# A change to a kernel

A Trainium2 kernel in raw Bass. Each change is traced through the code before it is run; then its result is given, and at the end why.

## The inputs

From the reference program:

~~~python
kernel_name = 'mk_lm_tower_d4_tok_ids512_r4_7ccc0a'
~~~

The reference program's inputs, by name, type and shape:

~~~text
x: int32 [8, 512]
L0_tok_conv_w: float32 [128, 8000, 3]
L0_attn_W_q: float32 [128, 128]
L0_attn_W_k: float32 [128, 128]
L0_attn_W_v: float32 [512, 128]
L0_attn_W_out: float32 [128, 512]
L0_ffn_gfc1_w: float32 [128, 128]
L0_ffn_gfc1_b: float32 [128]
L0_ffn_gfc2_w: float32 [8, 128]
L0_ffn_gfc2_b: float32 [8]
L0_ffn_W1: float32 [512, 128]
L0_ffn_b1: float32 [512]
L0_ffn_W2: float32 [128, 512]
L0_ffn_b2: float32 [128]
L0_ffn_ln_g: float32 [128]
L0_ffn_ln_b: float32 [128]
L0_ffn_tv_W1: float32 [8, 512, 128]
L0_ffn_tv_b1: float32 [8, 512]
L0_ffn_tv_W2: float32 [8, 128, 512]
L0_ffn_tv_b2: float32 [8, 128]
L0_ffn_tv_ln_g: float32 [8, 128]
L0_ffn_tv_ln_b: float32 [8, 128]
L1_attn_W_Q: float32 [128, 128]
L1_attn_W_K: float32 [128, 128]
L1_attn_W_V: float32 [128, 128]
L1_attn_W_G: float32 [128, 128]
L1_attn_W_O: float32 [128, 128]
L1_attn_gn_weight: float32 [128]
L1_attn_gn_bias: float32 [128]
L1_ffn_gate_weight: float32 [1, 128, 8]
L1_ffn_experts: float32 [8, 128, 128]
L2_attn_Wx: float32 [128, 64]
L2_attn_Wt: float32 [128, 64]
L2_attn_bt: float32 [64]
L2_attn_Wa: float32 [64, 1]
L2_attn_ba: float32 [1]
L2_ffn_router_w: float32 [8, 128]
L2_ffn_w_gate: float32 [8, 128, 256]
L2_ffn_w_up: float32 [8, 128, 256]
L2_ffn_w_down: float32 [8, 256, 128]
L3_attn_W: float32 [384, 128]
L3_attn_b: float32 [384]
L3_ffn_gate_w: float32 [64, 128]
L3_ffn_w1: float32 [64, 128, 64]
L3_ffn_w3: float32 [64, 128, 64]
L3_ffn_w2: float32 [64, 64, 128]
L3_ffn_sw1: float32 [128, 128]
L3_ffn_sw3: float32 [128, 128]
L3_ffn_sw2: float32 [128, 128]
~~~

## The kernel

This version passes the check below. Parts that the changes do not touch are left out, as marked.

~~~python
import numpy as np
import concourse.bass as bass
from concourse import mybir
from contextlib import ExitStack
F32 = mybir.dt.float32
I32 = mybir.dt.int32
U32 = mybir.dt.uint32
ALU = mybir.AluOpType
ACT = mybir.ActivationFunctionType
AX = mybir.AxisListType
P = 128
B, T, D = 8, 512, 128
NC_ = T // P
NT = B * NC_
# ... lines 15 to 17 left out
VOCAB, TAPS = 8000, 3
PAIRS = B // 2
LN_EPS = 1e-5
CE, CH, CAP = 64, 64, 256
ROUTE_SCALE = 2.5
class Layer(ExitStack):
    def __init__(self, nc):
        super().__init__()
        self.nc, self.sems = nc, []
    def semaphore(self, name):
        self.sems.append(self.nc.alloc_semaphore(name))
        return self.sems[-1]
    def sb(self, name, shape, dtype=F32):
        return self.enter_context(self.nc.sbuf_tensor(name, shape, dtype))
    def end(self):
        self.close()
        self.nc.clear_and_free_semaphores(self.sems)
        self.nc.all_engine_barrier()
class Signal:
    def __init__(self, ctx, nc, name, per=0):
        self.sem = ctx.semaphore(name)
        self.per = per
    def at(self, i, k):
        return i * self.per + k
def shape_constants():
    p = np.arange(P)
    t = np.arange(T)
    head = p // DH
    decay = np.log(1.0 - 2.0 ** (-5.0 - head.astype(np.float64)))
    shift = (p[:, None] + 1 == p[None, :])
    edge = (p[:, None] == P - 1) & (p[None, :] == 0)
    out = {
        "ident": np.eye(P),
        "prev": shift, "prev_edge": edge,
        "next": shift.T, "next_edge": edge.T,
        "causal": p[:, None] <= p[None, :],
        "same_head": head[:, None] == head[None, :],
        "head_col": head[:, None] == np.arange(NH)[None, :],
        "pair_mask": head[:, None] % 2 == (p // DV)[None, :],
        "parity": head[:, None] % 2 == np.arange(2)[None, :],
        "ones": np.ones((P, T)),
        "decay_q0": np.where(head[:, None] % 2 == 0, np.exp(decay[:, None] * t) / np.sqrt(float(DH)), 0.0),
        "decay_q1": np.where(head[:, None] % 2 == 1, np.exp(decay[:, None] * t) / np.sqrt(float(DH)), 0.0),
        "center": np.eye(P) - (head[:, None] == head[None, :]) / float(DH),
        "decay_k": np.exp(-decay[:, None] * t),
    }
    return {k: np.ascontiguousarray(v, dtype=np.float32) for k, v in out.items()}
class Memory:
    def __init__(self, ctx, nc, dram):
# ... lines 67 to 73 stand in the diff
    def sb(self, name, shape, dtype=F32):
        return self.ctx.enter_context(self.nc.sbuf_tensor(name, shape, dtype))
    def place(self, layer, name, at):
        self.w[name] = at
        self.loaded[name] = layer.semaphore(f"placed_{name}")
        return at, self.loaded[name], self.dram[name]
    def load(self, layer, name):
        src = self.dram[name]
        self.load_log.append(name)
        t = layer.enter_context(self.nc.sbuf_tensor(f"w_{name}_{len(self.load_log)}", list(src.shape), src.dtype))
        s = layer.semaphore(f"loaded_{name}_{len(self.load_log)}")
        self.w[name] = t
        self.loaded[name] = s
        return t, s, src
def part(view, c):
    return view[c].rearrange("p o d -> p (o d)") if isinstance(view, list) else view[:, c, :]
class Norm:
    def __init__(self, ctx, nc, m, tag, slots=(0, 1), tiles=NC_):
        self.nc, self.m, self.tiles = nc, m, tiles
        self.slots = slots
        n = len(slots)
        self.step = Signal(ctx, nc, tag + "_norm_step", 2 * n)
        self.var = Signal(ctx, nc, tag + "_norm_var", n)
        self.root = Signal(ctx, nc, tag + "_norm_root", n)
        self.ready = Signal(ctx, nc, tag + "_norm_ready", n)
    def vector_stats(self, dve, i, src):
        nc, m = self.nc, self.m
        for k, s in enumerate(self.slots):
            for c in range(self.tiles):
                last = nc.vector.bn_stats(m.nstat[s][:, c, :], part(src[k], c))
            last.then_inc(self.step.sem, 1)
    def vector_aggr(self, dve, i):
        nc, m, n = self.nc, self.m, len(self.slots)
        for k, s in enumerate(self.slots):
            dve.wait_ge(self.step.sem, self.step.at(i, k + 1))
            nc.vector.memset(m.fence[:, s:s + 1], 0.0)
            for c in range(self.tiles):
                last = nc.vector.bn_aggr(m.nmv[s][:, c, :], m.nstat[s][:, c, :])
            last.then_inc(self.step.sem, 1)
        for k, s in enumerate(self.slots):
            dve.wait_ge(self.step.sem, self.step.at(i, n + k + 1))
            nc.vector.tensor_scalar(m.nrstd[s][:, 0:self.tiles], m.nmv[s][:, 0:self.tiles, 1], LN_EPS, None, ALU.add).then_inc(self.var.sem, 1)
    def vector_scale(self, dve, i, src, out):
        nc, m = self.nc, self.m
        for k, s in enumerate(self.slots):
            dve.wait_ge(self.root.sem, self.root.at(i, k + 1))
            for c in range(self.tiles):
                last = nc.vector.tensor_scalar(out[k][:, c, :], part(src[k], c), m.nmv[s][:, c, 0:1],
                                               m.nrstd[s][:, c:c + 1], ALU.subtract, ALU.mult)
            last.then_inc(self.ready.sem, 1)
    def pair(self, i):
# ... lines 125 to 134 left out
def conv_attention_and_modulated_ffn(ctx, nc, m):
    S = range(2)
# ... lines 137 to 146 left out
    ids = m.sb("ids", [P, NT], I32)
# ... lines 148 to 150 left out
    rows = m.big[:, 0:NT * TAPS * D].rearrange("p (n k) -> p n k", n=NT)
# ... lines 152 to 158 left out
    ST = [m.ST[s][:, 0, 0:NS * P] for s in S]
    QP = lambda i, s: m.KM[s][:, 2 * (i % 2):2 * (i % 2) + 2, :].rearrange("p b t -> p (b t)")
    OT = [m.KM[s][:, 4:8, :] for s in S]
    A = [m.big[:, k * 4 * T:(k + 1) * 4 * T].rearrange("p (u c a t) -> p u c a t", u=4, c=2, a=2) for k in range(2)]
    v_even = ctx.sb("la_v", [P, 2, NC_, NH * DV])
    V = lambda i, s: m.big[:, (16 + 4 * s) * T:(20 + 4 * s) * T].rearrange("p (c n) -> p c n", c=NC_) if i % 2 else v_even[:, s, :, :]
# ... lines 165 to 171 left out
    UNITS = [(s, pair, half) for s in S for pair in range(NP) for half in range(2)]
# ... lines 173 to 190 left out
    HH = [m.big[:, (16 + 4 * s) * T:(20 + 4 * s) * T].rearrange("p (g n) -> p g n", g=G4) for s in S]
# ... lines 192 to 208 left out
    with nc.Block() as block:
        @block.sync
        def _(sp):
# ... lines 212 to 214 left out
            sp.dma_start(m.queues[0:CE * CAP, :].rearrange("(n p r) d -> p n (r d)", p=P, r=4),
                         m.zeros[:, :].rearrange("p (o x) -> p o x", o=1).broadcast_to([P, CE * CAP // T, T])).then_inc(m.queues_zero, 16)
# ... lines 217 to 229 left out
        def _(pool):
            pool.dma_start(ids[:, :], m.dram["ids"]).then_inc(ids_in.sem, 16)
            pool.wait_ge(ids_in.sem, 16)
            for n in range(NT):
# ... lines 234 to 246 left out
            for i in range(PAIRS):
                hs = norm.pair(i)
# ... lines 249 to 255 left out
        def _(dve):
# ... lines 257 to 262 left out
            def normed(i):
# ... lines 264 to 266 left out
                norm.vector(dve, i, norm.pair(i), XN)
# ... lines 268 to 304 left out
            def masks(i, us):
                for u in us:
                    s, pair, half = UNITS[u]
                    dve.wait_ge(sc_ps.sem, sc_ps.at(i, u + 1))
                    grp = 2 * s + pair
# ... lines 310 to 316 left out
            def residual(i):
                hs = norm.pair(i)
# ... lines 319 to 321 left out
            def gate_stats(i):
                dve.wait_ge(h_sb.sem, h_sb.at(i, 2))
                norm_g.vector_stats(dve, i, norm.pair(i))
                norm_g.vector_aggr(dve, i)
            def gate_norm(i):
                if i:
                    dve.wait_ge(gh_sb.sem, gh_sb.at(i - 1, 2))
                norm_g.vector_scale(dve, i, norm.pair(i), XG)
# ... lines 330 to 358 left out
            def inputs(i):
# ... lines 360 to 366 left out
                hs, res = norm.pair(i), RES(i)
# ... lines 368 to 377 left out
            def output(i):
                res = RES(i)
                for s in S:
# ... lines 381 to 383 left out
                    if i == 2 and s == 0:
                        dve.wait_ge(mh_sb.sem, mh_sb.at(0, 2))
                        norm_r.vector_stats(dve, 0, norm_r.pair(0))
                        norm_r.vector_aggr(dve, 0)
                    if i == 3 and s == 0:
                        dve.wait_ge(mh_sb.sem, mh_sb.at(2, 2))
                        norm_r.vector_scale(dve, 0, norm_r.pair(0), XN)
# ... lines 391 to 393 left out
            def scaled(i):
                hs, res = norm.pair(i), RES(i)
# ... lines 396 to 473 left out
        def _(act):
# ... lines 475 to 501 left out
            def outputs(i, s, pair):
                act.wait_ge(av_ps.sem, av_ps.at(i, 2 * s + pair + 1))
                if i:
                    act.wait_ge(y_ps.sem, y_ps.at(i - 1, s + 1))
                for x in range(2):
                    last = nc.scalar.copy(OT[s][:, 2 * pair + x, :], OB[x][:, :])
# ... lines 508 to 557 left out
        def _(pe):
# ... lines 559 to 616 left out
            def scores(i, us):
                for u in us:
                    s, pair, half = UNITS[u]
# ... lines 620 to 626 left out
                    for c in range(2):
                        for x in range(2):
                            r = 32 * (2 * pair + x)
# ... lines 630 to 633 left out
            def attend(i, s, pair):
                pe.wait_ge(a_sb.sem, a_sb.at(i, 8 * s + 4 * pair + 4))
                pe.wait_ge(st_sb.sem, st_sb.at(i, 4 + s + 1))
                if s == 0 and pair == 0:
                    if i:
                        pe.wait_ge(h_sb.sem, h_sb.at(i - 1, 2))
                else:
                    pe.wait_ge(ot_sb.sem, ot_sb.at(i, 2 * s + pair))
                for x in range(2):
                    g = 2 * pair + x
                    for c in range(NC_):
                        for par in range(2):
                            hd = 2 * g + par
                            nc.tensor.matmul(OB[x][DV * par:DV * par + DV, c * P:(c + 1) * P], V(i, s)[:, c, hd * DV:(hd + 1) * DV],
                                             A[(2 * s + pair) % 2][:, 2 * x + c // 2, c % 2, par, :], start=c == 0, stop=c == 0, skip_group_check=True)
                for c in range(1, NC_):
                    for x in range(2):
                        r = 32 * (2 * pair + x)
# ... lines 652 to 830 left out
def retention_and_balanced_experts(ctx, nc, m):
    S = range(2)
# ... lines 833 to 839 left out
    A = [m.big[:, s * 8 * T:(s + 1) * 8 * T].rearrange("p (u c a t) -> p u c a t", u=8, c=2, a=2) for s in S]
    VP = [[m.big[:, (16 + 2 * s + par) * T:(17 + 2 * s + par) * T].rearrange("p (c n) -> p c n", c=NC_) for par in range(2)] for s in S]
    V = [m.big[:, (20 + s) * T:(21 + s) * T].rearrange("p (c n) -> p c n", c=NC_) for s in S]
    Y, SQ = [m.big[:, (22 + s) * T:(23 + s) * T] for s in S], [m.ST[s][:, 1, :] for s in S]
    ST = [m.ST[s][:, 0, :] for s in S]
# ... lines 845 to 854 left out
    sq_sb, y_sb, var_ps, var_sb, root, rstd, wide_ps = (sig("sq_sb", 2), sig("y_sb", 2), sig("var_ps", 2), sig("var_sb", 2), sig("root", 1),
# ... lines 856 to 860 left out
    UNITS = [(s, half, pair) for s in S for half in range(2) for pair in range(2)]
    score_bank = lambda u, x: m.bank[2 * (u % 2) + x]
    N8 = NC_ * NH
    E, M, ITERS, HALVES = 8, T // 8, 8, 2
# ... lines 865 to 891 left out
    o = NT * (D + 1)
    KU0, QU0 = m.big[:, o:o + T], m.big[:, o + PAIRS * T:o + PAIRS * T + T]
    weight = lambda n, e: WT[n // TILES][:, n % NC_ * HE + n // NC_ % HB * E + e:n % NC_ * HE + n // NC_ % HB * E + e + 1]
    by_cb = lambda h: G8[h][:, :].rearrange("p (c b e) -> p c b e", c=NC_, b=HB)
    with nc.Block() as block:
# ... lines 897 to 927 left out
        def _(dve):
# ... lines 929 to 944 left out
            def masks(i, us):
                for u in us:
                    s, half, pair = UNITS[u]
                    dve.wait_ge(sc_ps.sem, sc_ps.at(i, u + 1))
                    for x in range(2):
                        nc.vector.tensor_tensor(A[s][:, 2 * (2 * pair + x) + half, :, :, :].rearrange("p c a t -> p (c a) t"),
# ... lines 951 to 953 left out
            def gate_norm(i):
# ... lines 955 to 957 left out
                norm_b.vector(dve, i, norm.pair(i), XB)
# ... lines 959 to 1030 left out
            for i in range(PAIRS):
                hs = norm.pair(i)
                if i + 1 < PAIRS:
                    masks(i, range(len(UNITS)))
                    norm.vector(dve, i, norm.pair(i + 1), XN)
# ... lines 1036 to 1062 left out
                for s in S:
                    dve.wait_ge(wide_ps.sem, wide_ps.at(i, s + 1))
                    nc.vector.tensor_tensor(Y[s], Y[s], OB[s][:, :], ALU.mult).then_inc(gn_sb.sem, 1)
                for s in S:
                    dve.wait_ge(gn_sb.sem, gn_sb.at(i, s + 1))
                    nc.vector.tensor_tensor(Y[s], Y[s], G[s], ALU.add).then_inc(sum_sb.sem, 1)
                if i + 1 == PAIRS:
                    ranked(0, 5)
                for s in S:
                    dve.wait_ge(th_sb.sem, th_sb.at(i, s + 1))
                    nc.vector.scalar_tensor_tensor(TH[s], TH[s], 1.0, Y[s], ALU.add, ALU.mult).then_inc(z_sb.sem, 1)
# ... lines 1074 to 1093 left out
            for k in range(ITERS):
                for part in range(6):
# ... lines 1096 to 1098 left out
                    elif part == 1:
                        dve.wait_ge(out_sb.sem, out_sb.at(2 * NC_ - 1, 1))
                        norm_a.vector_stats(dve, 0, norm.pair(0))
                    elif part == 4:
                        norm_a.vector_aggr(dve, 0)
            for r in range(M // 8):
                ranked(1, r)
                if r == 1:
                    norm_a.vector_scale(dve, 0, norm.pair(0), XN)
# ... lines 1108 to 1119 left out
        def _(act):
# ... lines 1121 to 1158 left out
            for i in range(PAIRS):
                for s in S:
                    act.wait_ge(av_ps.sem, av_ps.at(i, s + 1))
                    nc.scalar.activation(SQ[s], OB[s][:, :], ACT.Square).then_inc(sq_sb.sem, 1)
                    nc.scalar.activation(Y[s], OB[s][:, :], ACT.Copy, scale=w["gn"][:, 0:1]).then_inc(y_sb.sem, 1)
# ... lines 1164 to 1169 left out
                for s in S:
                    act.wait_ge(sum_sb.sem, sum_sb.at(i, s + 1))
                    nc.scalar.activation(TH[s], Y[s], ACT.Tanh, scale=0.5).then_inc(th_sb.sem, 1)
# ... lines 1173 to 1191 left out
        def _(pe):
# ... lines 1193 to 1234 left out
            def scores(i, us):
                for u in us:
                    s, half, pair = UNITS[u]
# ... lines 1238 to 1242 left out
                    for c in range(2):
                        for x in range(2):
                            r = 32 * (2 * pair + x)
# ... lines 1246 to 1268 left out
            def variances(i):
                for s in S:
                    pe.wait_ge(sq_sb.sem, sq_sb.at(i, s + 1))
                    pe.wait_ge(y_sb.sem, y_sb.at(i, s + 1))
# ... lines 1273 to 1413 left out
    def __init__(self, ctx, nc, m, tag, rows, E, per=1):
# ... lines 1415 to 1440 left out
def attention_and_experts(ctx, nc, m):
    S = range(2)
# ... lines 1443 to 1452 left out
    XA = m.big[:, 0:NT * (D + 1)].rearrange("p (n d) -> p n d", d=D + 1)
    o = NT * (D + 1)
    KU = m.big[:, o:o + PAIRS * T]
    QU = m.big[:, o + PAIRS * T:o + 2 * PAIRS * T]
# ... lines 1457 to 1470 left out
    E, H = 8, 256
# ... lines 1472 to 1511 left out
    XC = [m.big[:, B * B * D + B * D + s * T:B * B * D + B * D + (s + 1) * T].rearrange("p (c d) -> p c d", c=NC_) for s in S]
    XCT = [m.t512c[1][:, s, :] for s in S]
    BQ, BK = (m.big[:, B * B * D + k * B * D:B * B * D + (k + 1) * B * D] for k in (2, 3))
# ... lines 1515 to 1518 left out
    with nc.Block() as block:
# ... lines 1520 to 1541 left out
        def _(dve):
# ... lines 1543 to 1630 left out
            def project(i, step):
                if step == 0:
                    norm.vector_stats(dve, i - 1, norm.pair(i))
                    norm.vector_aggr(dve, i - 1)
                if step == 2:
# ... lines 1636 to 1638 left out
                    norm.vector_scale(dve, i - 1, norm.pair(i), XN)
# ... lines 1640 to 1867 left out
def batch_attention(ctx, nc, m):
    S = range(2)
# ... lines 1870 to 1874 left out
    PR = [m.big[:, l * L * D:(l + 1) * L * D] for l in range(L)]
    o = L * L * D
    V = [m.big[:, o + n * L * D:o + (n + 1) * L * D] for n in range(2)]
    QT, KT = m.big[:, o + 2 * L * D:o + 3 * L * D], m.big[:, o + 3 * L * D:o + 4 * L * D]
# ... lines 1879 to 1892 left out
    MX = [m.big[:, s * T:(s + 1) * T].rearrange("p (c d) -> p c d", c=NC_) for s in S]
# ... lines 1894 to 1903 left out
    with nc.Block() as block:
# ... lines 1905 to 1914 left out
        def _(dve):
            def add(c):
                for half in S:
# ... lines 1918 to 1920 left out
                    if c == NC_ - 1 and half == 0:
                        dve.wait_ge(h_sb.sem, h_sb.at(c, 1))
                        norm_m.vector(dve, 0, norm_m.pair(0), MX)
# ... lines 1924 to 2000 left out
        def _(pe):
# ... lines 2002 to 2020 left out
                    if c:
                        pe.wait_ge(q_sb.sem, q_sb.at(c - 1, s + 1))
                    for k in range(NC_):
                        nc.tensor.matmul(VP[s][:, k * P:(k + 1) * P], (XT[s] if c else XC[s])[:, k * P:(k + 1) * P], w["b_w"][:, 2 * D:3 * D],
                                         start=k == 0, stop=False, skip_group_check=True)
                    last = nc.tensor.matmul(VP[s][:, :].rearrange("p (l d) -> p l d", d=D), w["first_row"][:, :],
                                            w["b_b"][:, :].rearrange("p (o d) -> p o d", o=1).broadcast_to([P, NC_, D]), start=False, stop=True,
                                            skip_group_check=True)
                    last.then_inc(v_ps.sem, 1)
            for c in range(NC_):
                for half in S:
                    if c:
                        pe.wait_ge(qk.sem, made(c, 4 * half + 4))
                    if c and half == 0:
                        pe.wait_ge(sh_sb.sem, sh_sb.at(c - 1, 1))
                    for b in S:
                        o = 24 - 16 * half - 8 * b
                        for g in range(4):
                            last = nc.tensor.matmul(SP[32 * g:32 * g + 32, :], w["head_win"][:, o:o + 32],
                                                    QK[4 * half + g].rearrange("p (a b t) -> p a b t", b=2, t=P)[:, :, b, :],
                                                    start=half == 0 and b == 0, stop=half == 1 and b == 1)
                    last.then_inc(sc_ps.sem, 1)
                pe.wait_ge(sh_sb.sem, sh_sb.at(c, 1))
                if c:
                    pe.wait_ge(st.sem, st.at(c - 1, 2))
                for a in range(4):
                    last = nc.tensor.transpose(SPT[:, :].rearrange("p (l a y) -> p a l y", l=L, a=4)[:, a, :, :], SH[:, a * P:(a + 1) * P], w["ident"][:, :])
                last.then_inc(sct_ps.sem, 1)
                if c == 0:
                    values(0)
                if c + 1 < NC_:
                    project(c + 1)
                for half in S:
                    pe.wait_ge(pv.sem, pv.at(c, 4 * half + 4))
                    if c:
                        pe.wait_ge(h_sb.sem, h_sb.at(c - 1, half + 1))
                    every = m.big[:, 4 * half * L * D:4 * (half + 1) * L * D].rearrange("p (l m d) -> p l m d", l=4, m=L)
                    for k in range(L):
                        last = nc.tensor.matmul(OUT[half][:, :].rearrange("p (l d) -> p l d", d=D), w["ident"][:, :], every[:, :, k, :],
                                                start=k == 0, stop=k == L - 1)
                    last.then_inc(sum_ps.sem, 1)
            for s in S:
                pe.wait_ge(norm_m.ready.sem, s + 1)
                for k in range(NC_):
                    last = nc.tensor.transpose(TURN[s][:, k * P:(k + 1) * P], MX[s][:, k, :], w["ident"][:, :])
                last.then_inc(mt_ps.sem, 1)
def capacity_mixture(ctx, nc, m):
    S = range(2)
    w = m.w
# ... lines 2070 to 2076 stand in the diff
    late = [(n, *m.load(ctx, n)) for n in ("iota", "earlier", "spare", "sw1", "sw3", "sw2")]
    sig = named("cr_")
    R8 = 2 * NC_
    R9 = R8 + 1
    XNA = m.big[:, 0:NT * D].rearrange("p (n d) -> p n d", d=D)
    GX = [m.XT, m.t512a]
    area = [m.KM[s][:, :, :].rearrange("p a t -> p (a t)") for s in S]
    ne = lambda v: v.rearrange("p (n e) -> p n e", e=CE)
    en = lambda v: v.rearrange("p (e n) -> p e n", n=R9)
    SC = [area[0][:, p * T:(p + 1) * T] for p in S]
    OH = [ne(area[0][:, (2 + k) * T:(3 + k) * T]) for k in S]
    M, INCL, KEEP = (area[1][:, n * CE * R9:(n + 1) * CE * R9] for n in range(3))
    v8 = ctx.sb("cr_v8", [P, R8, 8])
    i8 = ctx.sb("cr_i8", [P, R8, 8], U32)
    ids, pos, val, slot, alt, part_of = (ctx.sb("cr_" + n, [P, 2, R8]) for n in ("ids", "pos", "val", "slot", "alt", "part"))
    sidx = ctx.sb("cr_sidx", [P, PAIRS, 2 * R8], I32)
    vsum = ctx.sb("cr_vsum", [P, R8])
    norms = [Norm(ctx, nc, m, f"cr{p}", slots=(2 * p, 2 * p + 1)) for p in S]
    B_STEPS, C_STEPS = 8, 12
    gx_ps, gx_sb, lg_ps, sc_sb = sig("xt_ps", 2), sig("xt_sb", 2), sig("lg_ps", 1), sig("sc_sb", 1)
    bst, cst, cu_sb, pos_ps, idx_sb, kept = sig("bst", B_STEPS), sig("cst", C_STEPS), sig("cu_sb", 1), sig("pos_ps", 1), sig("idx_sb", 1), sig("kept", 1)
    scattered, keep_in = sig("scattered", 0), sig("keep_in", 0)
    nth = lambda i: i // 2 - (i % 2 == 0)
    TB = lambda i, s: m.bank[2 * (i % 2) + s]
    LG, COUNT = (lambda i: m.bank[4 + i % 2]), (lambda i: m.bank[6 + i % 2])
    tiles = lambda i, s: XNA[:, (2 * i + s) * NC_:(2 * i + s + 1) * NC_, :]
    sig = named("cs_")
    SG = [m.t512b[s][:, :] for s in S]
    SHARED_G = lambda i, s: (TB(i, 0), LG(i))[s]
    SHARED_U = lambda i, s: (TB(i, 1), COUNT(i))[s]
# ... lines 2107 to 2113 stand in the diff
    XT = lambda u: m.XT[u % 2]
    TH = lambda u: m.t512a[u % 2][:, u // 2 % 2 * CAP:(u // 2 % 2 + 1) * CAP]
    AA = lambda u: m.t512b[u % 2][:, u // 2 % 2 * CAP:(u // 2 % 2 + 1) * CAP]
    x_in = [sig(f"x_in{u}", 16) for u in range(SLOTS)]
    y_out = [sig(f"y_out{u}", 16) for u in range(SLOTS)]
# ... lines 2119 to 2127 stand in the diff
    BACK = [m.KM[b // 2 % 2][:, 4 * (b % 2):4 * (b % 2) + 2, :].rearrange("p k (c d) -> p k c d", c=NC_) for b in range(4)]
    got = [[sig(f"got{b}_{k}") for k in range(2)] for b in range(B)]
    summed, first, stored = sig("summed"), sig("first"), sig("stored")
    with nc.Block() as block:
        @block.sync
        def _(sp):
            for _, t, sem, src in late:
                sp.dma_start(t[:, :], src).then_inc(sem, 16)
            sp.dma_start(w13[:, :, :].rearrange("p e n -> p (e n)"), m.dram["w13"]).then_inc(w13_in, 16)
            sp.dma_start(w2.rearrange("p q n -> p (q n)"), m.dram["w2_pairs"]).then_inc(w2_in, 16)
            sp.wait_ge(scattered.sem, 16 * 2 * NT)
            for u in range(UN):
                if u >= SLOTS:
                    sp.wait_ge(x_free.sem, u - SLOTS + 1)
                sp.dma_start(nd(X(u)), rows(m.queues, u)).then_inc(x_in[u % SLOTS].sem, 16)
            for b in range(B):
                sp.wait_ge(summed.sem, b + 1)
                sp.dma_start(m.out[b, :, :].rearrange("(c p) d -> p c d", p=P), m.h[:, b * NC_:(b + 1) * NC_, :]).then_inc(stored.sem, 16)
            sp.wait_ge(stored.sem, 16 * B)
        @block.gpsimd
        def _(pool):
            def scatter(i):
                if i:
                    pool.wait_ge(norms[i % 2].ready.sem, norms[i % 2].ready.at(nth(i), 2))
                pool.wait_ge(idx_sb.sem, i + 1)
                for s in S:
                    for c in range(NC_):
                        if i == 0 and s == 0 and c == NC_ - 1:
                            root(3)
                        for k in range(2):
                            q = k * R8 + s * NC_ + c
                            pool.indirect_dma_start(
                                out=m.queues, out_offset=bass.IndirectOffsetOnAxis(ap=sidx[:, i, q:q + 1].bitcast(U32), axis=0),
                                in_=tiles(i, s)[:, c, :], in_offset=None).then_inc(scattered.sem, 16)
            root = lambda i: norms[i % 2].gpsimd(pool, nth(i))
            nc.gpsimd.memset(KEEP, 1.0).then_inc(keep_in.sem, 1)
            pool.wait_ge(keep_in.sem, 1)
            nc.gpsimd.memset(en(KEEP)[:, :, 0:1], 0.0).then_inc(keep_in.sem, 1)
            root(1)
            pool.wait_ge(m.queues_zero, 16)
            root(2)
            for i in range(PAIRS):
                scatter(i)
            for u in range(UN):
                pool.wait_ge(y_sb.sem, u + 1)
                pool.dma_start(rows(m.results, u), nd(Y(u))).then_inc(y_out[u % SLOTS].sem, 16)
            for u in range(SLOTS):
                pool.wait_ge(y_out[u].sem, 16 * UN // SLOTS)
            pool.wait_ge(kept.sem, 2 * PAIRS)
# ... lines 2177 to 2186 left out
        def _(dve):
            def stats(i):
                norms[i % 2].vector_stats(dve, nth(i), norms[i % 2].pair(i))
                norms[i % 2].vector_aggr(dve, nth(i))
            def scale(i):
                norms[i % 2].vector_scale(dve, nth(i), norms[i % 2].pair(i), [tiles(i, s) for s in S])
            def choose(i):
# ... lines 2194 to 2199 left out
                over = lambda v: v.rearrange("p (n o) -> p n o", o=1).broadcast_to([P, R8, CE])
                iota = w["iota"][:, :].rearrange("p (o e) -> p o e", o=1).broadcast_to([P, R8, CE])
# ... lines 2202 to 2221 left out
            def place(i):
# ... lines 2223 to 2235 left out
                link(nc.vector.scalar_tensor_tensor(slot[:, :, :], ids[:, :, :], float(CAP), pos[:, :, :], ALU.mult, ALU.add))
                link(nc.vector.tensor_scalar(val[:, :, :], pos[:, :, :], float(CAP), None, ALU.is_lt))
# ... lines 2238 to 2248 left out
                nc.vector.tensor_copy(idx[:, i, :], place_of[:, i, :]).then_inc(kept.sem, 1)
                dve.wait_ge(idx_sb.sem, i + 1)
            def shared_products(i):
                for s in S:
                    dve.wait_ge(sg_sb.sem, sg_sb.at(i, s + 1))
                    nc.vector.tensor_tensor(SG[s], SG[s], SHARED_G(i, s)[:, :], ALU.mult).then_inc(s1_sb.sem, 1)
                for s in S:
                    dve.wait_ge(s1_sb.sem, s1_sb.at(i, s + 1))
                    dve.wait_ge(su_ps.sem, su_ps.at(i, s + 1))
                    nc.vector.tensor_tensor(SG[s], SG[s], SHARED_U(i, s)[:, :], ALU.mult).then_inc(s2_sb.sem, 1)
            def shared_sum(i):
                for s in S:
                    dve.wait_ge(sy_ps.sem, sy_ps.at(i, s + 1))
                    h = m.h[:, (2 * i + s) * NC_:(2 * i + s + 1) * NC_, :]
                    nc.vector.tensor_tensor(h, SHARED_Y(i, s)[:, :].rearrange("p (c d) -> p c d", c=NC_), h, ALU.add).then_inc(sh_sb.sem, 1)
            def routed_sum(b):
                for k in range(2):
                    dve.wait_ge(got[b][k].sem, 16 * NC_)
                    for c in range(NC_):
                        q = k * R8 + b % 2 * NC_ + c
                        h = m.h[:, b * NC_ + c, :]
                        last = nc.vector.scalar_tensor_tensor(h, BACK[b % 4][:, k, c, :], share[:, b // 2, q:q + 1], h, ALU.mult, ALU.add)
                    last.then_inc((summed if k else first).sem, 1)
                    if k == 0:
                        dve.wait_ge(first.sem, b + 1)
            stats(1)
            dve.wait_ge(m.loaded["iota"], 16)
            dve.wait_ge(keep_in.sem, 2)
            choose(0)
            scale(1)
            stats(2)
            dve.wait_ge(m.loaded["spare"], 16)
            place(0)
            shared_products(0)
            scale(2)
            stats(3)
            shared_sum(0)
            choose(1)
            scale(3)
            place(1)
            for i in range(2, PAIRS):
                choose(i)
                shared_products(i - 1)
                place(i)
                shared_sum(i - 1)
            shared_products(PAIRS - 1)
            shared_sum(PAIRS - 1)
            def last_part(u):
# ... lines 2297 to 2303 stand in the diff
                dve.wait_ge(a_sb.sem, u + 1)
                if u >= DEEP:
                    dve.wait_ge(y_ps.sem, u - DEEP + 1)
                nc.vector.tensor_tensor(AA(u), TH(u), GU(u)[:, CAP:2 * CAP], ALU.mult).then_inc(aa_sb.sem, 1)
                if u >= 2:
                    last_part(u - 2)
            last_part(UN - 2)
            last_part(UN - 1)
            dve.wait_ge(sh_sb.sem, sh_sb.at(PAIRS - 1, 2))
            for b in range(B):
                routed_sum(b)
        @block.scalar
        def _(act):
            def scores(i):
                for s in S if i else ():
                    act.wait_ge(gx_ps.sem, gx_ps.at(i - 1, s + 1))
                    if i >= 2:
                        act.wait_ge(su_ps.sem, su_ps.at(i - 2, s + 1))
                    nc.scalar.copy(GX[i % 2][s][:, :], TB(i, s)[:, :]).then_inc(gx_sb.sem, 1)
                act.wait_ge(lg_ps.sem, i + 1)
                if i >= 2:
                    act.wait_ge(cu_sb.sem, i - 1)
                nc.scalar.activation(SC[i % 2], LG(i)[:, :], ACT.Sigmoid).then_inc(sc_sb.sem, 1)
            def shared_gate(i):
                for s in S:
                    act.wait_ge(sg_ps.sem, sg_ps.at(i, s + 1))
                    if i:
                        act.wait_ge(sy_ps.sem, sy_ps.at(i - 1, s + 1))
                    nc.scalar.activation(SG[s], SHARED_G(i, s)[:, :], ACT.Sigmoid).then_inc(sg_sb.sem, 1)
            scores(0)
            scores(1)
            for i in range(PAIRS):
                shared_gate(i)
                if i + 2 < PAIRS:
                    scores(i + 2)
            act.wait_ge(su_ps.sem, su_ps.at(PAIRS - 1, 2))
            for u in range(UN + 1):
                if u < UN:
                    act.wait_ge(xt_ps.sem, u + 1)
                    if u >= ROOM:
                        act.wait_ge(gu_ps.sem, u - ROOM + 1)
                    nc.scalar.copy(XT(u)[:, :], XP(u)[:, :]).then_inc(xt_sb.sem, 1)
                if u >= 1:
                    v = u - 1
                    act.wait_ge(gu_ps.sem, v + 1)
                    if v >= DEEP:
                        act.wait_ge(aa_sb.sem, v - DEEP + 1)
                    nc.scalar.activation(TH(v), GU(v)[:, 0:CAP], ACT.Tanh, scale=0.5).then_inc(th_sb.sem, 1)
        @block.tensor
        def _(pe):
            def gate(i):
# ... lines 2355 to 2361 left out
                for s in S:
                    if i:
                        pe.wait_ge(gx_sb.sem, gx_sb.at(i - 1, s + 1))
                    for c in range(NC_):
                        n = s * NC_ + c
                        last = nc.tensor.matmul(LG(i)[:, n * CE:(n + 1) * CE], GX[i % 2][s][:, c * P:(c + 1) * P], w["c_gate"][:, :], start=True, stop=True)
# ... lines 2368 to 2373 left out
                nc.tensor.matmul(into, w["earlier"][:, :], en(M)[:, :, 1:R9].rearrange("p e n -> p n e"), start=True, stop=False)
                nc.tensor.matmul(into, w["ones"][:, 0:P], en(INCL)[:, :, 0:R8].rearrange("p e n -> p n e"), start=False, stop=True).then_inc(pos_ps.sem, 1)
            def shared_hidden(i):
                for s in S:
                    if s == 0:
                        if i:
                            pe.wait_ge(gx_sb.sem, gx_sb.at(i - 1, 2))
                    else:
                        pe.wait_ge(sc_sb.sem, i + 1)
                    nc.tensor.matmul(SHARED_G(i, s)[:, :], w["sw1"][:, :], GX[i % 2][s][:, :], start=True, stop=True).then_inc(sg_ps.sem, 1)
                for s in S:
                    if s == 1:
                        pe.wait_ge(cst.sem, cst.at(i, 2))
                    nc.tensor.matmul(SHARED_U(i, s)[:, :], w["sw3"][:, :], GX[i % 2][s][:, :], start=True, stop=True).then_inc(su_ps.sem, 1)
            def shared_out(i):
                for s in S:
                    pe.wait_ge(s2_sb.sem, s2_sb.at(i, s + 1))
                    for c in range(NC_):
                        last = nc.tensor.matmul(SHARED_Y(i, s)[:, c * P:(c + 1) * P], SG[s][:, c * P:(c + 1) * P], w["sw2"][:, :], start=True, stop=True)
                    last.then_inc(sy_ps.sem, 1)
            pe.wait_ge(m.loaded["c_gate"], 16)
            gate(0)
            pe.wait_ge(m.loaded["earlier"], 16)
            count(0)
            gate(1)
            for name in ("sw1", "sw3", "sw2"):
                pe.wait_ge(m.loaded[name], 16)
            shared_hidden(0)
            shared_out(0)
            gate(2)
            count(1)
            for i in range(1, PAIRS - 1):
                shared_hidden(i)
                count(i + 1)
                shared_out(i)
                if i + 2 < PAIRS:
                    gate(i + 2)
            shared_hidden(PAIRS - 1)
            shared_out(PAIRS - 1)
            pe.wait_ge(sh_sb.sem, sh_sb.at(PAIRS - 1, 2))
            pe.wait_ge(w13_in, 16)
            pe.wait_ge(w2_in, 16)
            for u in range(UN + 3):
                if u < UN:
                    pe.wait_ge(x_in[u % SLOTS].sem, 16 * (u // SLOTS + 1))
                    if u >= ROOM:
                        pe.wait_ge(xt_sb.sem, u - ROOM + 1)
                    for n in range(2 * QC):
                        last = nc.tensor.transpose(XP(u)[:, n * P:(n + 1) * P], X(u)[:, n * P:(n + 1) * P], w["ident"][:, :])
                    last.then_inc(xt_ps.sem, 1)
# ... lines 2424 to 2431 stand in the diff
                                                    XT(v)[:, a * CAP:(a + 1) * CAP], start=True, stop=True)
                            if k == a == 0:
                                last.then_inc(x_free.sem, 1)
                    last.then_inc(gu_ps.sem, 1)
                if u >= 3:
                    v = u - 3
                    pe.wait_ge(aa_sb.sem, v + 1)
# ... lines 2439 to 2445 stand in the diff
    m.nstat = [m.sb(f"nstat{s}", [P, NC_, 6]) for s in range(4)]
    m.nmv = [m.sb(f"nmv{s}", [P, NC_, 2]) for s in range(4)]
    m.nrstd = [m.sb(f"nrstd{s}", [P, NC_]) for s in range(4)]
    m.fence = m.sb("fence", [P, 4])
    m.pool_fence = m.sb("pool_fence", [P, 2])
    m.minus_half = m.sb("minus_half", [P, 64])
    m.XN = [m.sb(f"XN{s}", [P, NC_, D]) for s in range(2)]
    m.XT = [m.sb(f"XT{s}", [P, T]) for s in range(2)]
    m.t512a = [m.sb(f"t512a{s}", [P, T]) for s in range(2)]
    m.t512b = [m.sb(f"t512b{s}", [P, T]) for s in range(2)]
    m.t512c = [m.sb(f"t512c{s}", [P, 2, T]) for s in range(2)]
    m.KM = [m.sb(f"KM{s}", [P, NH, T]) for s in range(2)]
    m.A = [m.big[:, s * 4 * T:(s + 1) * 4 * T].rearrange("p (a c t) -> p a c t", a=4, c=NC_) for s in range(2)]
    o = 8 * T
    m.V = [m.big[:, o + s * 4 * T:o + (s + 1) * 4 * T].rearrange("p (c n) -> p c n", c=NC_) for s in range(2)]
    o = 16 * T
    m.OT = [m.big[:, o + s * 4 * T:o + (s + 1) * 4 * T].rearrange("p (g n) -> p g n", g=NC_) for s in range(2)]
    m.XNA = m.big[:, 0:8 * T].rearrange("p (n d) -> p n d", d=D)
    m.XTA = m.big[:, 8 * T:16 * T]
    m.KTOK = [m.sb(f"KTOK{s}", [P, 3, D]) for s in range(2)]
    m.ST = [m.sb(f"ST{s}", [P, 3, T]) for s in range(2)]
def build(nc, dram, out, upto=None):
    whole = Layer(nc)
    with whole:
        m = Memory(whole, nc, dram)
        workspace(m)
        m.out = out
        m.queues = nc.dram_tensor("queues", (CE * CAP + 2 * NT * P, D), F32).ap()
        m.results = nc.dram_tensor("results", (CE * CAP, D), F32).ap()
        m.zeros = m.sb("zeros", [P, T])
        m.queues_zero = whole.semaphore("queues_zero")
        m.early = ["ones", "causal", "same_head", "head_col", "wq", "wk", "wv", "wout"]
        with nc.Block() as block:
            @block.gpsimd
            def _(pool):
                nc.gpsimd.memset(m.minus_half[:, :], -0.5)
                nc.gpsimd.memset(m.zeros[:, :], 0.0)
                nc.gpsimd.memset(m.h_more[:, NT:NT + 2 * NC_, :], 0.0)
        for layer in LAYERS[:upto]:
            own = Layer(nc)
            layer(own, nc, m)
            own.end()
        if upto is not None:
            stored = whole.semaphore("stored")
            with nc.Block() as block:
                @block.sync
                def _(sp):
                    sp.dma_start(out.rearrange("b (c p) d -> p (b c) d", p=P), m.h[:, :, :]).then_inc(stored, 16)
                    sp.wait_ge(stored, 16)
LAYERS = [conv_attention_and_modulated_ffn, retention_and_balanced_experts, attention_and_experts,
          batch_attention, capacity_mixture]
def laid_out(inputs):
    a = {k: np.asarray(v) for k, v in inputs.items()}
    row = lambda x: np.ascontiguousarray(x)
    out = dict(shape_constants())
    out["ids"] = row(a["x"].reshape(NT, P).T)
    out["table"] = row(a["L0_tok_conv_w"].transpose(1, 2, 0).reshape(VOCAB, TAPS * D))
# ... lines 2503 to 2505 left out
    out["wout"] = row(a["L0_attn_W_out"].T.reshape(NC_, P, D).transpose(1, 0, 2).reshape(P, NC_ * D))
    E, R = 8, 16
    rep = lambda x: row(np.repeat(x, R, axis=-1))
    spread = lambda x: row(np.concatenate([x[:, None, :], np.zeros((E, R - 1, x.shape[1]), x.dtype)], axis=1).reshape(P, -1))
    out["gfc1"] = row(a["L0_ffn_gfc1_w"].T)
    out["gfc1_b"] = row(a["L0_ffn_gfc1_b"].reshape(P, 1))
    out["gfc2_rep"] = rep(a["L0_ffn_gfc2_w"].T)
    out["gfc2_b"] = rep(a["L0_ffn_gfc2_b"]).reshape(P, 1)
    out["task_b1"] = spread(a["L0_ffn_tv_b1"])
    out["b1"] = row(a["L0_ffn_b1"].reshape(4, P).T)
    tb2 = spread(a["L0_ffn_tv_b2"])
    tb2[1] = a["L0_ffn_b2"]
    out["task_b2"] = tb2
    zeros = np.zeros((P - 1 - E, 2 * D), np.float32)
    out["ln_rows"] = row(np.concatenate([
        np.concatenate([a["L0_ffn_ln_g"], a["L0_ffn_ln_b"]])[None],
        np.concatenate([a["L0_ffn_tv_ln_g"], a["L0_ffn_tv_ln_b"]], axis=1), zeros]))
    coef = np.zeros((P, P), np.float32)
    coef[0], coef[1:1 + E] = 1.0 - 0.03 * E, 0.03
    out["ln_coef"] = coef
    p = np.arange(P)
    out["gate_row"] = row(np.stack([p % R == 0, p == 1], axis=1).astype(np.float32))
    out["gate_pad"] = row(np.concatenate([np.zeros((P, R)), p[:, None] % R == np.arange(R)[None], np.zeros((P, R))], axis=1).astype(np.float32))
    out["task_W1"] = row(a["L0_ffn_tv_W1"].reshape(E, 512, 8, R).transpose(0, 3, 2, 1).reshape(P, 8 * 512))
    out["task_W2"] = row(a["L0_ffn_tv_W2"].reshape(E, D, 4, 8, R).transpose(0, 4, 3, 2, 1).reshape(P, 8 * 4 * D))
    out["W1"] = row(a["L0_ffn_W1"].T)
    out["W2"] = row(a["L0_ffn_W2"].reshape(D, 4, P).transpose(2, 1, 0).reshape(P, 4 * D))
    for n in "QKGO":
        out["r_w" + n.lower()] = row(a["L1_attn_W_" + n])
    out["r_wvt"] = row(a["L1_attn_W_V"].T)
    out["gn"] = row(np.stack([a["L1_attn_gn_weight"], a["L1_attn_gn_bias"]], axis=1))
    out["gate_w"] = row(a["L1_ffn_gate_weight"][0])
    out["experts"] = row(a["L1_ffn_experts"].transpose(1, 0, 2).reshape(D, 8 * D))
    q = np.arange(B * 8)
    later = (p[:, None] // 8 == q[None] // 8) & (p[:, None] > q[None])
    out["later_expert"] = row(later.astype(np.float32))
    wx, wt = a["L2_attn_Wx"], a["L2_attn_Wt"]
    out["a_wx"], out["a_wt"] = row(wx), row(wt)
    out["a_bt"] = row(np.tile(a["L2_attn_bt"], 2).reshape(P, 1))
    wa = np.zeros((P, 62), np.float32)
    wa[0:64, 30], wa[64:128, 31] = a["L2_attn_Wa"][:, 0], a["L2_attn_Wa"][:, 0]
    out["a_wa"] = wa
    out["a_ba"] = row(np.tile(a["L2_attn_ba"], P).reshape(P, 1))
    out["router"] = row(a["L2_ffn_router_w"].T)
    out["ramp"] = row(np.tile(np.arange(64, 0, -1, dtype=np.float32), (P, 1)))
    out["wgu"] = row(np.concatenate([a["L2_ffn_w_gate"], a["L2_ffn_w_up"]], axis=2).transpose(1, 0, 2).reshape(P, -1))
    out["wdown"] = row(a["L2_ffn_w_down"].reshape(8, 2, P, D).transpose(2, 0, 1, 3).reshape(P, -1))
    qkv = lambda x: x.reshape((NH, 3, DH) + x.shape[1:]).swapaxes(0, 1).reshape(x.shape)
    out["b_w"] = row(qkv(a["L3_attn_W"]).T)
    out["b_b"] = row(np.tile(qkv(a["L3_attn_b"])[2 * D:], (P, 1)))
    out["b_col"] = row(qkv(a["L3_attn_b"]).reshape(3, P).T)
    out["first_row"] = np.repeat((p == 0).astype(np.float32)[:, None], P, axis=1)
    out["head_win"] = np.concatenate([np.zeros((P, 24)), p[:, None] // DH == np.arange(NH)[None], np.zeros((P, 24))], axis=1).astype(np.float32)
    out["c_gate"] = row(a["L3_ffn_gate_w"].T)
    out["iota"] = row(np.tile(np.arange(CE, dtype=np.float32), (P, 1)))
    out["earlier"] = row((p[:, None] < p[None, :]).astype(np.float32))
    out["spare"] = row((CE * CAP + np.arange(2 * NT)[None, :] * P + p[:, None]).astype(np.float32))
    for n in ("sw1", "sw3", "sw2"):
# ... lines 2564 to 2573 stand in the diff
    from concourse.bass_utils import run_bass_kernel_spmd
    nc = bacc.Bacc("TRN2", target_bir_lowering=False, num_devices=1)
    arrays, dram = {}, {}
    for name, a in laid_out(inputs).items():
        arrays["in_" + name] = a
        dram[name] = nc.dram_tensor("in_" + name, a.shape, mybir.dt.from_np(a.dtype), kind="ExternalInput").ap()
    out = nc.dram_tensor("out_h", (B, T, D), F32, kind="ExternalOutput").ap()
    build(nc, dram, out)
    r = run_bass_kernel_spmd(nc, [arrays], core_ids=[0])
    return r.results[0]["out_h"]
~~~

## The check

Each version is built for the chip and then run in the instruction-level simulator with its race detector on. The run must end, and the outputs must be finite and agree with the reference within bounds. A version can fail by a data race, a semaphore race, a deadlock, NaN or inf, wrong values, a read of memory that it has not written, or a refusal by the build. The simulator fills memory that was never written with NaN and refuses most reads of bytes that still belong to an earlier tile.

## Change 1, to the kernel above

~~~diff
--- before.py
+++ after.py
@@ -67,7 +67,9 @@
         self.ctx, self.nc, self.dram = ctx, nc, dram
         self.h_more = self.sb("h", [P, NT + 2 * NC_, D])
         self.h = self.h_more[:, 0:NT, :]
-        self.bank = [ctx.enter_context(nc.psum_tensor(f"bank{n}", [P, T], F32)) for n in range(8)]
+        self.bank = [ctx.enter_context(nc.psum_tensor(f"bank{n}", [P, T], F32)) for n in range(4)]
+        self.bank_pair = [ctx.enter_context(nc.psum_tensor(f"bank_pair{n}", [P, 2, T], F32)) for n in range(2)]
+        self.bank += [pair[:, n, :] for pair in self.bank_pair for n in range(2)]
         self.w = {}
         self.loaded = {}
         self.load_log = []
@@ -2070,7 +2072,7 @@
     named = lambda tag: lambda name, per=0: Signal(ctx, nc, tag + name, per)
     w13 = ctx.sb("w13", [P, CE, 2 * CH])
     w13_in, w2_in = ctx.semaphore("loaded_w13"), ctx.semaphore("loaded_w2")
-    w2 = m.big[:, NT * D:NT * D + CE // 2 * 2 * D].rearrange("p (q n) -> p q n", n=2 * D)
+    w2 = m.big[:, NT * D:NT * D + CE // 2 * D].rearrange("p (q n) -> p q n", n=D)
     place_of = ctx.sb("place", [P, PAIRS, 4 * NC_])
     share = ctx.sb("share", [P, PAIRS, 4 * NC_])
     idx = ctx.sb("cc_idx", [P, PAIRS, 4 * NC_], I32)
@@ -2107,7 +2109,7 @@
     SHARED_Y = SHARED_G
     sg_ps, su_ps, sg_sb, s1_sb, s2_sb, sy_ps, sh_sb = (sig(n, 2) for n in ("g_ps", "u_ps", "g_sb", "s1_sb", "s2_sb", "y_ps", "h_sb"))
     sig = named("ce_")
-    UN, SLOTS, DEEP, ROOM = CE // 2, 8, 4, 2
+    UN, SLOTS, DEEP, GATED, ROOM = CE // 2, 8, 4, 2, 2
     QC = CAP // P
     X = lambda u: m.KM[0][:, u % SLOTS, :]
     Y = lambda u: m.KM[1][:, u % SLOTS, :]
@@ -2119,9 +2121,8 @@
     x_free, xt_ps, xt_sb, gu_ps, th_sb, a_sb = (sig(n) for n in ("x_free", "xt_ps", "xt_sb", "gu_ps", "th_sb", "a_sb"))
     aa_sb, y_ps, y_sb = (sig(n) for n in ("aa_sb", "y_ps", "y_sb"))
     XP = lambda u: m.bank[u % 2]
-    GU = lambda u: m.bank[2 + u % DEEP]
-    YP = lambda u: m.bank[6 + u % 2]
-    acf = lambda v: v.rearrange("p (a c f) -> p a c f", a=2, c=QC)
+    GU = lambda u: m.bank[2 + u % GATED]
+    YP = lambda u: m.bank_pair[u % 2][:, :, 0:QC * D]
     rows = lambda t, u: t[u * 2 * CAP:(u + 1) * 2 * CAP, :].rearrange("(a p c) d -> p a (c d)", a=2, c=QC)
     nd = lambda v: v.rearrange("p (a n) -> p a n", a=2)
     sig = named("cc_")
@@ -2297,7 +2298,7 @@
                 dve.wait_ge(y_ps.sem, u + 1)
                 if u >= SLOTS:
                     dve.wait_ge(y_out[u % SLOTS].sem, 16 * (u // SLOTS))
-                nc.vector.tensor_scalar(acf(Y(u)), YP(u)[:, :].rearrange("p (c a f) -> p a c f", a=2, c=QC), 0.5, None, ALU.mult).then_inc(y_sb.sem, 1)
+                nc.vector.tensor_scalar(nd(Y(u)), YP(u), 0.5, None, ALU.mult).then_inc(y_sb.sem, 1)
             for u in range(UN):
                 dve.wait_ge(th_sb.sem, u + 1)
                 nc.vector.scalar_tensor_tensor(TH(u), TH(u), 1.0, GU(u)[:, 0:CAP], ALU.add, ALU.mult).then_inc(a_sb.sem, 1)
@@ -2424,8 +2425,8 @@
                 if 1 <= u <= UN:
                     v = u - 1
                     pe.wait_ge(xt_sb.sem, v + 1)
-                    if v >= DEEP:
-                        pe.wait_ge(aa_sb.sem, v - DEEP + 1)
+                    if v >= GATED:
+                        pe.wait_ge(aa_sb.sem, v - GATED + 1)
                     for k in range(2):
                         for a in range(2):
                             last = nc.tensor.matmul(GU(v)[a * CH:(a + 1) * CH, k * CAP:(k + 1) * CAP], w13[:, 2 * v + a, k * CH:(k + 1) * CH],
@@ -2439,7 +2440,9 @@
                     if v >= ROOM:
                         pe.wait_ge(y_sb.sem, v - ROOM + 1)
                     for c in range(QC):
-                        last = nc.tensor.matmul(YP(v)[:, c * 2 * D:(c + 1) * 2 * D], AA(v)[:, c * P:(c + 1) * P], w2[:, v, :], start=True, stop=True)
+                        for a in range(2):
+                            last = nc.tensor.matmul(YP(v)[:, a, c * D:(c + 1) * D], AA(v)[a * CH:(a + 1) * CH, c * P:(c + 1) * P],
+                                                    w2[a * CH:(a + 1) * CH, v, :], start=True, stop=True)
                     last.then_inc(y_ps.sem, 1)
 def workspace(m):
     m.big = m.sb("big", [P, 12288 + 0])
@@ -2564,10 +2567,7 @@
         out[n] = row(a["L3_ffn_" + n])
     out["w13"] = row(np.concatenate([a["L3_ffn_w1"], a["L3_ffn_w3"]], axis=2).transpose(1, 0, 2).reshape(P, -1))
     w2 = a["L3_ffn_w2"].reshape(CE // 2, 2, CH, D)
-    pairs = np.zeros((2, CH, CE // 2, 2, D), w2.dtype)
-    for e in range(2):
-        pairs[e, :, :, e] = w2[:, e].transpose(1, 0, 2)
-    out["w2_pairs"] = pairs.reshape(P, -1)
+    out["w2_pairs"] = row(w2.transpose(1, 2, 0, 3).reshape(P, -1))
     return out
 def kernel(**inputs):
     import concourse.bacc as bacc
~~~

### Trace

Step 1. The hunks in order.
- Memory: `self.bank` is built from four [P, T] PSUM tensors plus the halves of two new [P, 2, T] tensors, `bank_pair`.
- `w2` in `m.big`: width per pair goes from 2*D to D.
- A new constant, `GATED = 2`.
- `GU` goes from four banks to two. `YP` goes from one bank to a two-bank view. `acf` goes.
- `last_part`: the evacuation reads `YP(u)` into `nd(Y(u))`.
- The PE wait before the gate matmuls counts by GATED instead of DEEP.
- The down projection: per `c`, two K=64 matmuls instead of one K=128 matmul.
- Host: `w2_pairs` loses its zero blocks.

Step 2. PSUM space. Four tensors of 512 fp32 are four 2 KiB banks, and two of 1024 fp32 are 4 KiB each. The total is 4*2 + 2*4 = 16 KiB, all 8 banks, as before. The list comprehension runs `for pair ... for n in range(2)`, so bank[4], bank[5] are pair 0 and bank[6], bank[7] are pair 1. With T=512 each half is one whole 2 KiB bank, given that the tensors start at bank boundaries, which sizes of whole banks permit.

Step 3. Does an access pattern in `self.bank` still serve where a tensor handle stood? The printed uses are `m.bank[...][:, :]`, partition and column slices, and `.rearrange` on the result. Slicing a view whose middle index was an integer is already done in this kernel: `X(u)` is `m.KM[0][:, u % SLOTS, :]` and is sliced again as `X(u)[:, n * P:(n + 1) * P]`. Uses in omitted lines are not visible; the printed ones work.

Step 4. `w2` layout. CE//2 * D = 32*128 = 4096 columns, from NT*D = 4096 to 8192, within 12288 and clear of XNA at 0 to 4096. The view is [128, 32, 128]. On the host, `w2` is (32, 2, 64, 128); `transpose(1, 2, 0, 3)` gives (2, 64, 32, 128), reshaped to (128, 4096). The DMA sizes agree. Partition a*64+h, pair v holds expert 2v+a, hidden row h. The gate side writes `GU(v)[a * CH:(a + 1) * CH, ...]` from `w13[:, 2 * v + a, ...]`, so the partition order matches. The load is waited for by `pe.wait_ge(w2_in, 16)`.

Step 5. Down projection operands. `AA(v)[a * CH:(a + 1) * CH, c * P:(c + 1) * P]` is [64, 128] and `w2[a * CH:(a + 1) * CH, v, :]` is [64, 128]; both start at partition 0 or 64. The output is [128, 128] in half `a`, columns c*128 on. The Trainium skill's TensorE page takes the row tile from where the two SBUF operands start, at 0/32/64/96, so 0 and 64 are legal and agree. One output is 512 bytes inside one bank.

Step 6. Do the row tiles collide? The skill's PSUM page says different row tiles may not write one bank at the same time. For v=0 the order is a=0 into bank 4, a=1 into bank 5, then c=1: a=0 into bank 4, a=1 into bank 5. Row tile 0 only ever meets bank 4 and row tile 64 only bank 5. For v=1 these are banks 6 and 7. Neighbouring full-row matmuls go to banks 0 and 1 (XP) and 2 and 3 (GU). No shared bank arises. Each matmul has start=True, stop=True and disjoint columns; clearing bits for the c=1 columns leaves the c=0 data intact, and nothing accumulates.

Step 7. Is one increment on the last of four matmuls enough? `last.then_inc(y_ps.sem, 1)` hangs on a=1, c=QC-1. The TensorE page says matmuls finish in program order, tiled ones included, so `y_ps` covers both banks.

Step 8. The evacuation. `nc.vector.tensor_scalar(nd(Y(u)), YP(u), 0.5, None, ALU.mult)` reads [P, 2, 256] with an outer step of 512 elements and writes [P, 2, 256] contiguous. The advanced page allows one instruction to read several PSUM banks. It has one PSUM input, and the partition is dim 0. Columns written per half: c=0 gives 0..127 and c=1 gives 128..255, so every element read was written. The value for (p, a, c, f) lands at a*256 + c*128 + f, which is what `rows` asks: `"(a p c) d -> p a (c d)"`. The input transposes put block n = 2a+c at columns a*CAP + c*P, so AA column c*P+p is row p*2+c. Order agrees.

Step 9. GU with two banks. GU(0)=bank 2, GU(1)=bank 3, GU(2)=bank 2. For v=2 PE waits `aa_sb` >= 1: AA(0) is finished. That DVE product is the last reader of GU(0): before it come `dve.wait_ge(a_sb.sem, u + 1)` for the TH product that read the first half, and `th_sb` for the ACT Tanh. So all three readers precede the overwrite. For v=17 the wait is aa_sb >= 16, AA(15), the same bank 3. For v=31 it is aa_sb >= 30, AA(29). TH and AA keep four slots, guarded by the unchanged DEEP waits: ACT waits aa_sb >= v-3, and DVE waits y_ps >= u-3.

Step 10. Could the tighter wait close a cycle? PE trip u+1 waits xt_sb for XT(u), aa(u-2) for GU(u), then aa(u-2) again for Y(u-2), and y_sb >= u-3. DVE trip u does AA(u) and then `last_part(u - 2)`, which needs Y(u-2) from PE trip u+1; that needs AA(u-2), done two DVE trips earlier. y_sb >= u-3 needs last_part(u-4), done in DVE trip u-2. ACT's copy of XT(u) waits gu_ps >= u-1, GU(u-2), issued in PE trip u-1; its preceding TH(u-2) waits for the same GU(u-2) and for AA(u-6). First trips: PE 0 transposes X(0), PE 1 transposes X(1) and makes GU(0), PE 2 makes GU(1), PE 3 makes GU(2) after AA(0), then Y(0). AA(0) needs only TH(0), and ACT makes that at its trip 1 after copying XT(1), whose transposes were in PE 1. DVE reaches last_part(0) in trip 2, after AA(2), which needs GU(2) from PE 3; PE then issues Y(0) with no further wait on DVE. At the end PE 34 makes Y(31) after AA(31), waiting y_sb >= 30, last_part(29), done in DVE trip 31 before the trailing calls. Every dependency points backward.

Step 11. YP reuse and entry. Y(2) reuses pair 0 and waits y_sb >= 1, after last_part(0) read both banks. On entry banks 4 and 5 were LG/SHARED_Y/SHARED_G and banks 6 and 7 COUNT/SHARED_U. `pe.wait_ge(sh_sb.sem, sh_sb.at(PAIRS - 1, 2))` stands before the loop; the last DVE sum follows s2 on every bank's last product and the gate activations. Banks 4 and 5 are thus free. The GU banks 2 and 3, once TB(1, s), are covered too.

Step 12. `acf` has no remaining printed use, and `DEEP` is still defined and used. SBUF does not grow.

Step 13. Weighing. No fault stands. The riskiest new access is the pair of row tiles writing PSUM together; `YP(v)[:, a, c * D:(c + 1) * D]` gives each row tile its own bank. The residual doubt is a use of `m.bank` in an omitted line. The forecast is that the version passes.

Verdict before the run: it passes the check (chance of passing: 88 in 100).

### Result

The version passed the check. It also gave the right result on a Trainium2 chip.

## Why change 1 passed

A near version failed with a data race:

~~~text
PsumBankConflict: PSUM bank conflict (core 0): DVE READ(two_banks) and the earlier PE WRITE(two_banks) both use PSUM bank 6, partitions 0-31, and nothing orders them: the earlier instruction is PE instruction #5857 and engine DVE is only synchronized with PE instructions through #5846.
Prior Instruction I-19633 :  PE Matmult out=[dt.float32@two_banks_set+384:[[1024, 128], [1, 128]]] in=[dt.float32@big_set+4224:[[12288, 64], [1, 128]], dt.float32@t512b1_set+128:[[512, 64], [1, 128]]] start_tensor_calc=True stop_tensor_calc=True tile_size=(64, 128) tile_position=(0, 0) 
[cut]
~~~

From that version to this one:

~~~diff
--- before.py
+++ after.py
@@ -68,7 +68,7 @@
         self.h_more = self.sb("h", [P, NT + 2 * NC_, D])
         self.h = self.h_more[:, 0:NT, :]
-        self.bank = [ctx.enter_context(nc.psum_tensor(f"bank{n}", [P, T], F32)) for n in range(6)]
-        self.two_banks = ctx.enter_context(nc.psum_tensor("two_banks", [P, 2, T], F32))
-        self.bank += [self.two_banks[:, n, :] for n in range(2)]
+        self.bank = [ctx.enter_context(nc.psum_tensor(f"bank{n}", [P, T], F32)) for n in range(4)]
+        self.bank_pair = [ctx.enter_context(nc.psum_tensor(f"bank_pair{n}", [P, 2, T], F32)) for n in range(2)]
+        self.bank += [pair[:, n, :] for pair in self.bank_pair for n in range(2)]
         self.w = {}
         self.loaded = {}
@@ -2110,5 +2110,5 @@
     sg_ps, su_ps, sg_sb, s1_sb, s2_sb, sy_ps, sh_sb = (sig(n, 2) for n in ("g_ps", "u_ps", "g_sb", "s1_sb", "s2_sb", "y_ps", "h_sb"))
     sig = named("ce_")
-    UN, SLOTS, DEEP, ROOM = CE // 2, 8, 4, 2
+    UN, SLOTS, DEEP, GATED, ROOM = CE // 2, 8, 4, 2, 2
     QC = CAP // P
     X = lambda u: m.KM[0][:, u % SLOTS, :]
@@ -2122,6 +2122,6 @@
     aa_sb, y_ps, y_sb = (sig(n) for n in ("aa_sb", "y_ps", "y_sb"))
     XP = lambda u: m.bank[u % 2]
-    GU = lambda u: m.bank[2 + u % DEEP]
-    YP = lambda u: m.two_banks[:, :, u % 2 * CAP:(u % 2 + 1) * CAP]
+    GU = lambda u: m.bank[2 + u % GATED]
+    YP = lambda u: m.bank_pair[u % 2][:, :, 0:QC * D]
     rows = lambda t, u: t[u * 2 * CAP:(u + 1) * 2 * CAP, :].rearrange("(a p c) d -> p a (c d)", a=2, c=QC)
     nd = lambda v: v.rearrange("p (a n) -> p a n", a=2)
@@ -2426,6 +2426,6 @@
                     v = u - 1
                     pe.wait_ge(xt_sb.sem, v + 1)
-                    if v >= DEEP:
-                        pe.wait_ge(aa_sb.sem, v - DEEP + 1)
+                    if v >= GATED:
+                        pe.wait_ge(aa_sb.sem, v - GATED + 1)
                     for k in range(2):
                         for a in range(2):
~~~

The easiest place to break was PSUM sharing between the down projection of one unit and the evacuation of an earlier one. Here `YP = lambda u: m.bank_pair[u % 2][:, :, 0:QC * D]` gives even units banks 4 and 5 and odd units banks 6 and 7. PE writes Y(v) after `pe.wait_ge(y_sb.sem, v - ROOM + 1)`, with ROOM 2, so the last reader of the same pair, `last_part(v - 2)`, has finished; `last_part(v - 1)` may still be reading, but in the other pair.

The near version placed both parities in the same two banks, at column offset `u % 2 * CAP`. The same wait then left DVE's read of one unit and PE's write of the next unordered in bank 6. The message shows this: the PE write starts at `two_banks_set+384`, columns 384 to 511, the odd half's second block. That DVE was reading the even half is likely; the message does not print its columns. Disjoint columns do not help: the PSUM page's rule is bank by 32-partition quadrant, not address.

The two further banks came from GU, cut from four to two. `pe.wait_ge(aa_sb.sem, v - GATED + 1)` keeps that safe, since the product AA(v-2) is the last reader of GU(v-2), which lies in the bank that GU(v) overwrites.

The trace in hindsight. Steps 6, 9 and 11 decided it: each row tile has its own bank, GU reuse follows `aa_sb`, and pair reuse follows `y_sb`. Step 11 checks only the same-parity reuse and does not spell out that the neighbouring unit's read lies in other banks, which is what the near version lacked. Step 3 rested on left-out uses of `m.bank`, and step 2 on bank-aligned placement; the pass settles both for the simulator, and the correct chip result supports the two-bank read and the row tiles there.

To carry over. When PSUM outputs are repacked for double buffering, check that a unit being read and the next being written differ in bank (or quadrant), not merely in columns, and that any banks taken from another buffer have that buffer's reuse wait shortened to match.
